# A change to a kernel

A Trainium2 kernel in raw Bass. Each change is traced through the code before it is run; then its result is given, and at the end why.

## The inputs

From the reference program:

~~~python
kernel_name = 'mk_conv_preact_d4_conv_nchw256_r4_baff97'
~~~

The reference program's inputs, by name, type and shape:

~~~text
x: float32 [32, 64, 28, 28]
L0_conv_fc1_w: float32 [16, 64]
L0_conv_fc2_w: float32 [256, 16]
L0_conv_fc2_b: float32 [256]
L0_conv_weight: float32 [4, 64, 64, 3, 3]
L1_conv_weight: float32 [64, 64, 3, 3]
L1_conv_w_scale: float32 [4]
L1_conv_ps_scale_p: float32 [4]
L1_conv_ps_scale_n: float32 [4]
L3_conv_w_proj: float32 [192, 64]
L3_conv_b_proj: float32 [192]
L3_conv_gn_w: float32 [64]
L3_conv_gn_b: float32 [64]
L3_conv_w_out: float32 [64, 64]
L3_conv_b_out: float32 [64]
~~~

## The kernel

This version passes the check below. Parts that the changes do not touch are left out, as marked.

~~~python
from contextlib import ExitStack
import numpy as np
import concourse.bass as bass
from concourse import mybir
B, C, H, W = 32, 64, 28, 28
T = H * W
NP = B // 2
HC = H // 2
CH = HC * W
BANK = 512
HID, KEXP = 16, 4
NG, GC = 4, 16
HP, WP = H + 2, W + 2
FLAT = HP * WP - 2
NH, DK = 4, 16
# ... lines 16 to 21 stand in the diff
F32, BF16, F16 = mybir.dt.float32, mybir.dt.bfloat16, mybir.dt.float16
ALU = mybir.AluOpType
ACT = mybir.ActivationFunctionType
AX = mybir.AxisListType
FIELDS = [
    ("ident", 128), ("pair_mean", 128), ("fold", 64), ("dct", TT),
    ("fc1", 2 * HID), ("fc2", KEXP * 128), ("fc2_b", KEXP),
    ("l1_sw", NG), ("l1_sps", NG), ("l1_sign", 1),
    ("wq", 128), ("wk", 128), ("wv", 128), ("bq", 1), ("bk", 1), ("bv", 128),
    ("gn_w", 1), ("gn_b", 1), ("w_out", C), ("b_out", 1),
# ... lines 32 to 41 left out
ROWS_HM, ROWS_L, ROWS_ALL = DK * 6, DK * 7, DK * 7 + 2
def build(nc, x_in, params, w0_in, w1_in, out):
    ctx = ExitStack()
    with ctx:
        def sb(name, shape, dt=F32):
            return ctx.enter_context(nc.sbuf_tensor(name, shape, dt))
        def sem(name):
            return ctx.enter_context(nc.semaphore(name))
        x = sb("x", [128, NP, T])
        par = sb("par", [128, PARAMS])
        def P(name, rows=128):
            return par[0:rows, AT[name][0]:AT[name][1]]
# ... lines 54 to 57 left out
        gmean = sb("gmean", [128, NP])
# ... lines 59 to 61 left out
        tot = sb("tot", [128, NP])
        root = sb("root", [128, NP])
        tmp = sb("tmp", [128, NP])
        mean1 = sb("mean1", [128, NP])
# ... lines 66 to 72 stand in the diff
            n = int(np.prod(shape[1:])) * mybir.dt.size(dt) // 4
            a = arena[0:shape[0], cut[0]:cut[0] + n]
            cut[0] += n
            assert cut[0] <= ARENA, cut[0]
            if dt is not F32:
                a = a.bitcast(dt)
            names = " ".join("abcde"[:len(shape) - 1])
            if len(shape) > 2:
                a = a.rearrange(f"p ({names}) -> p {names}", **dict(zip("abcde", shape[1:])))
            return a
        w0 = part([128, KEXP, C * 9])
        agg = part([128, C * 9])
        aggd = part([128, 9, 2, C])
        convw = [part([128, 9, 128]) for _ in range(2)]
        pad0 = [part([128, HP, WP]) for _ in range(2)]
# ... lines 88 to 107 left out
        capped = part([128, T], BF16)
        quant = [part([128, NG, T], BF16) for _ in range(4)]
        end1 = cut[0]
        cut[0] = 0
        xn2 = [part([128, T]) for _ in range(2)]
        x_t = [part([TT, NT, 128]) for _ in range(2)]
        row_dct = [part([128, T]) for _ in range(2)]
        row_t = [part([TT, NT, 128]) for _ in range(2)]
        end2 = cut[0]
        cut[0] = 0
        qs = [part([128, NH, T], BF16) for _ in range(4)]
        ks = [part([128, NH, T], BF16) for _ in range(4)]
        vs = [part([TT, NT, NH, 2 * DK]) for _ in range(4)]
        probs = [[part([TT, T]) for _ in range(NH)] for _ in range(2)]
        xs = part([128, T])
        q32 = part([128, T])
        k32 = part([128, T])
# ... lines 125 to 134 stand in the diff
        ps = ctx.enter_context(nc.psum_tensor("ps", [128, 8, BANK], F32))
        def two(bank, cols=CH, rows=slice(0, 128)):
            return ps[rows, bank:bank + 2, 0:cols]
        def halves(a):
            return a.rearrange("p (c n) -> p c n", c=2)
        def xp(p):
            return x[:, bass.ds(p, 1), :].rearrange("p a t -> p (a t)")
        def col(a, p):
            return a[:, bass.ds(p, 1)]
        def lin(f, s0, i, per):
            return f(s0) if i is None else i * (f(s0 + per) - f(s0)) + f(s0)
# ... lines 146 to 178 left out
        s_xs = sem("s_xs")
        s_pool = sem("s_pool")
        s_stack = [sem(f"s_stack{n}") for n in range(2)]
        s_mrow = sem("s_mrow")
        s_s = sem("s_s")
# ... lines 184 to 193 stand in the diff
                    for e in (nc.sync.engine, nc.gpsimd.engine, nc.vector.engine)}
        s_init = sem("s_init")
        block = ctx.enter_context(nc.Block())
        AHEAD = 6
        def has_qk(s):
            return s % 2 == 1 and (s + 3) // 2 < NP
        def has_v(s):
            return s % 2 == 0 and (s + 2) // 2 < NP
        def has_out(s):
# ... lines 203 to 209 stand in the diff
                if has_max(s, u):
                    yield u, "max"
                if u == U_MT and s + 1 < B:
                    yield u, "mt"
                if u == U_Q and has_qk(s):
                    yield u, "q"
                if u == U_K and has_qk(s):
                    yield u, "k"
                if u == U_V and has_v(s):
                    yield u, "v"
                if u == U_OUT and has_out(s):
                    yield u, "out"
        FIRST = ["q", "k", "v"] + ["max"] * NU + ["mt"] + ["q", "k"] + ["max"] * AHEAD
# ... lines 223 to 229 stand in the diff
            return 1 + sum(has_v(t) for t in range(s))
        def n_out(s):
# ... lines 232 to 238 stand in the diff
            for s in range(4):
                step(s, None)
            with eng.Fori(0, STEP_LOOP[1]) as i:
                for j in range(4):
                    step(4 + j, i)
            for s in range(B - 4, B):
                step(s, None)
        def pair_steps(step, eng):
            for p in range(4):
                step(p, None)
            with eng.Fori(0, PAIR_LOOP[1]) as i:
                for j in range(2):
                    step(4 + j, i)
            for p in (NP - 2, NP - 1):
                step(p, None)
        def at_pair(p, i):
            return p if i is None else 2 * i + p
        def wait_apart(eng, semaphore, value):
            eng.wait_ge(semaphore, value)
            if not isinstance(value, int):
                eng.sem_inc(s_passed[eng.engine], 1)
        @block.sync
        def _(sp):
            sp.dma_start(par[:, :], params).then_inc(s_par, 16)
            x_dram = x_in.rearrange("(n i) c h w -> (i c) n (h w)", i=2)
            out_dram = out.rearrange("(n i) c h w -> (i c) n (h w)", i=2)
            for q in range(4):
# ... lines 266 to 269 left out
                if q == 0:
                    sp.dma_start(w0[:, :, :].rearrange("p k n -> p (k n)"), w0_in).then_inc(s_par, 16)
            sp.dma_start(w1_raw.rearrange("p g y n -> p (g y n)"), w1_in).then_inc(s_w1, 16)
            def shift_step(p, i):
                wait_apart(sp, s_split, lin(lambda q: q + 1, p, i, 2))
                for im in range(2):
                    if p >= 1:
                        wait_apart(sp, s_psum1, lin(lambda q: 8 * (q - 1) + 4 * im + 4, p, i, 2))
                    for g in range(NG):
                        for k in range(2):
                            src = split1[im * C + g * GC:im * C + (g + 1) * GC, k, :]
                            over = bass.AP(src.tensor, src.offset, [list(src.ap)[0], [1, 3], [1, FLAT]])
                            sp.dma_start(shifted[im][k * 3 * GC:(k + 1) * 3 * GC, g, 0:FLAT],
                                         over).then_inc(s_shift[im], 16)
            pair_steps(shift_step, sp)
            def stack(im, s, i):
                to = (s + 3) % 4
                for h in range(NH):
                    r = im * C + h * DK
                    qp, kp = q_parts[r:r + DK, :, :], k_parts[r:r + DK, :, :]
                    for part in range(2):
                        rows = slice(part * 3 * DK, (part + 1) * 3 * DK)
                        sp.dma_start(qs[to][rows, h, :],
                                     qp[:, part:part + 1, :].to_broadcast([DK, 3, T])).then_inc(s_stack[im], 16)
                        sp.dma_start(ks[to][rows, h, :], kp[:, :, :]).then_inc(s_stack[im], 16)
# ... lines 295 to 305 stand in the diff
            minus_max(0, -1, None)
# ... lines 307 to 312 stand in the diff
                        wait_apart(sp, s_s, lin(lambda t: NU * t, s, i, 4))
                    stack(0, s, i)
                if has_v(s):
# ... lines 316 to 326 stand in the diff
            l3_steps(l3_dma, sp)
            sp.wait_ge(s_done, NP)
            sp.dma_start(out_dram[:, NP - 1, :], x[:, NP - 1, :]).then_inc(s_out, 16)
            sp.wait_ge(s_out, 16 * NP)
        @block.gpsimd
        def _(pool):
            def low(p, i):
                pool.wait_ge(s_hi, lin(lambda q: q + 1, p, i, 2))
                nc.gpsimd.tensor_tensor(
                    split1[:, 1, :].rearrange("p (y x) -> p y x", y=HP)[:, 1:1 + H, 1:1 + W],
                    xn1[:, :].rearrange("p (y x) -> p y x", y=H),
# ... lines 338 to 386 stand in the diff
            def roots(layer):
                act.wait_ge(s_var, layer + 1)
                nc.scalar.activation(root[:, :], tot[:, :], ACT.Sqrt).then_inc(s_root, 1)
            roots(0)
            act.wait_ge(s_l0v, 3)
            nc.scalar.activation(prob[:, :, :], logit[:, :, :], ACT.Exp).then_inc(s_l0s, 1)
            def l0(p, i):
# ... lines 394 to 396 left out
                nc.scalar.activation(convw[p % 2][:, :, :].rearrange("p (b t) n -> p b (t n)", b=3),
                                     ps[:, 0:3, 0:3 * 128], ACT.Copy).then_inc(s_convw, 1)
            pair_steps(l0, act)
            roots(1)
            def l1(p, i):
# ... lines 402 to 405 left out
                nc.scalar.activation(
                    split1[:, 0, :].rearrange("p (y x) -> p y x", y=HP)[:, 1:1 + H, 1:1 + W],
                    xn1[:, :].rearrange("p (y x) -> p y x", y=H), ACT.Copy).then_inc(s_hi, 1)
                if p >= 1:
                    quantise(p - 1, i)
            def quantise(p, i):
                for u in range(2 * NG):
# ... lines 413 to 415 left out
                    nc.scalar.activation(halves(rounded[u % 4]), two(2 * (u % 2)), ACT.Identity,
                                         bias=magic[:, 0:1], scale=ratio[:, u % NG:u % NG + 1]
# ... lines 418 to 422 left out
            def l2(p, i):
                for k, to in ((0, x_t), (2, row_t)):
                    act.wait_ge(s_t2, lin(lambda q: 4 * q + k + 1, p, i, 2))
                    for b, (t0, t1) in enumerate(((0, 4), (4, NT))):
                        nc.scalar.activation(
                            to[p % 2][:, t0:t1, :].rearrange("p t n -> p (t n)"),
                            ps[0:TT, 4 * (k // 2) + b, 0:(t1 - t0) * 128], ACT.Copy).then_inc(s_e2, 1)
# ... lines 430 to 435 stand in the diff
                    act.wait_ge(s_s, lin(lambda t: NU * t + u + 1, s, i, 4))
                    if s >= 1 or jt >= 2:
# ... lines 438 to 450 stand in the diff
                pe.wait_ge(s_stat, 2 * layer + 1)
                nc.tensor.matmul(ps[:, bank, 0:NP], P("pair_mean"), chan[:, :],
                                 start=True, stop=True).then_inc(s_gmean, 1)
                pe.wait_ge(s_stat, 2 * layer + 2)
                nc.tensor.matmul(ps[:, bank, NP:2 * NP], P("pair_mean"), tot[:, :],
# ... lines 456 to 459 left out
            nc.tensor.matmul(ps[0:2 * HID, 6, 0:NP], P("fc1"), pooled[:, :], start=True, stop=True).then_inc(s_l0t, 1)
            pe.wait_ge(s_l0v, 2)
            for k in range(KEXP):
                last = nc.tensor.matmul(ps[:, 5, k * NP:(k + 1) * NP],
                                        P("fc2", 2 * HID)[:, k * 128:(k + 1) * 128],
# ... lines 465 to 494 left out
            def l1_conv(p, i):
                for im in range(2):
                    pe.wait_ge(s_shift[im], lin(lambda q: 32 * NG * (q + 1), p, i, 2))
# ... lines 498 to 530 left out
            def l2(p, i):
# ... lines 532 to 542 left out
                for t in range(NT):
                    last = nc.tensor.matmul(ps[:, 2 + t // 4, (t % 4) * TT:(t % 4 + 1) * TT],
                                            x_t[q2][:, t, :], P("dct", TT), start=True, stop=True)
# ... lines 546 to 549 left out
                for t in range(NT):
                    last = nc.tensor.transpose(
                        ps[0:TT, 4 + t // 4, (t % 4) * 128:(t % 4 + 1) * 128],
                        row_dct[q2][:, t * TT:(t + 1) * TT], P("ident"))
# ... lines 554 to 557 left out
                for t in range(NT):
                    last = nc.tensor.matmul(ps[:, 6 + t // 4, (t % 4) * TT:(t % 4 + 1) * TT],
                                            row_t[q2][:, t, :], P("dct", TT), start=True, stop=True)
                last.then_inc(s_t2, 1)
# ... lines 562 to 677 stand in the diff
            chain = [0, 0, None]
            def link(ins, apart=False):
                chain[0] += 1
                ins.then_inc(s_dve, 1)
                n = chain[0]
                n = n if chain[2] is None else chain[2] * chain[1] + n
                if apart:
                    wait_apart(dve, s_dve, n)
                else:
                    dve.wait_ge(s_dve, n)
            def stats(p):
                for c in range(2):
                    last = v.bn_stats(bn[:, c, :], halves(xp(p))[:, c, :])
                link(last, apart=True)
                link(v.bn_aggr(mv_pair[:, :], bn[:, :, :].rearrange("p a b -> p (a b)")))
                link(v.tensor_scalar(mv[:, bass.ds(p, 1), :].rearrange("p a b -> p (a b)"), mv_pair[:, :],
                                     1.0, None, ALU.mult))
            def group_stats(layer, mean, var, gm, gr, bank=7):
# ... lines 696 to 700 left out
                v.tensor_tensor(tot[:, :], tot[:, :], var, ALU.add).then_inc(s_stat, 1)
                dve.wait_ge(s_gmean, 2 * layer + 2)
                v.tensor_scalar(tot[:, :], ps[:, bank, NP:2 * NP], EPS, None, ALU.add).then_inc(s_var, 1)
# ... lines 704 to 709 left out
            def normalise(to, p, like=None):
                src = xp(p) if like is None else like(xp(p))
                return v.tensor_scalar(to, src, col(gmean, p), col(grstd, p), ALU.subtract, ALU.mult)
            def looped(step, eng_range, links):
                first, rounds, size = eng_range
# ... lines 715 to 721 left out
            v.memset(aggd[:, :, :, :], 0.0).then_inc(s_init, 1)
            for b in pad0:
                last = v.memset(b[:, :, :], 0.0)
            last.then_inc(s_init, 1)
            dve.wait_ge(s_init, 2)
# ... lines 727 to 732 left out
            v.tensor_tensor(pooled[:, :], dev[:, :], grstd[:, :], ALU.mult).then_inc(s_l0v, 1)
            dve.wait_ge(s_l0t, 1)
            v.tensor_scalar(hid[:, :], ps[0:2 * HID, 6, 0:NP], 0.0, None, ALU.max).then_inc(s_l0v, 1)
# ... lines 736 to 741 left out
            v.tensor_tensor(logit[:, :, :], logit[:, :, :],
                            lmax[:, :].unsqueeze(2).to_broadcast([128, NP, KEXP]), ALU.subtract).then_inc(s_l0v, 1)
# ... lines 744 to 834 left out
            def add_sums(p, i):
                pr = at_pair(p, i)
                dve.wait_ge(s_sum, lin(lambda q: q + 1, p, i, 2))
                v.tensor_tensor(halves(xp(pr)), halves(xp(pr)), two(4 + 2 * (p % 2)), ALU.add).then_inc(s_sumx, 1)
# ... lines 839 to 853 left out
            def l2(p, i):
                pr = at_pair(p, i)
                dve.wait_ge(s_t2, lin(lambda q: 4 * q + 2, p, i, 2))
                for b, (t0, t1) in enumerate(((0, 4), (4, NT))):
                    v.tensor_copy(
                        row_dct[p % 2].rearrange("p (v y) -> p y v", y=H)[:, 4 * t0:4 * t1, :],
                        ps[:, 2 + b, 0:(t1 - t0) * TT].rearrange("p (y v) -> p y v", v=W)).then_inc(s_v2, 1)
# ... lines 861 to 863 left out
                for b, (t0, t1) in enumerate(((0, 4), (4, NT))):
                    xc = xp(pr).rearrange("p (k v) -> p v k", v=W)[:, 4 * t0:4 * t1, :]
                    v.tensor_tensor(xc, xc, ps[:, 6 + b, 0:(t1 - t0) * TT].rearrange("p (v k) -> p v k", k=H),
                                    ALU.add).then_inc(s_v2, 1)
# ... lines 868 to 875 left out
            group_stats(3, mv[:, :, 0], mv[:, :, 1], gmean, grstd)
            link(v.tensor_tensor(mean1[:, :], dev[:, :], grstd[:, :], ALU.mult))
            link(v.tensor_tensor(rstd1[:, :], grstd[:, :], grstd[:, :], ALU.mult))
            link(v.tensor_tensor(rstd1[:, :], rstd1[:, :], mv[:, :, 1], ALU.mult))
            group_stats(4, mean1[:, :], rstd1[:, :], shift3, scale3)
            link(v.tensor_scalar(scale3[:, :], scale3[:, :], P("gn_w"), None, ALU.mult))
# ... lines 882 to 988 stand in the diff
    def put(name, value, rows=slice(0, 128)):
        par[rows, AT[name][0]:AT[name][1]] = value
    def diag2(m):
# ... lines 992 to 995 left out
    put("ident", np.eye(128, dtype=f))
# ... lines 997 to 1002 left out
    put("dct", np.kron(np.eye(4, dtype=f), d.T), slice(0, TT))
    put("fc1", diag2(a["L0_conv_fc1_w"].T))
# ... lines 1005 to 1016 left out
    put("bq", np.tile(b[:, 0].reshape(C), 2)[:, None])
    put("bk", np.tile(b[:, 1].reshape(C), 2)[:, None])
    put("bv", np.broadcast_to(np.tile(b[:, 2].reshape(C), 2), (128, 128)))
# ... lines 1020 to 1024 left out
    put("b_out", np.tile(a["L3_conv_b_out"], 2)[:, None])
# ... lines 1026 to 1030 left out
def kernel(**inputs):
# ... lines 1032 to 1037 left out
    args = [nc.dram_tensor(n, v.shape, mybir.dt.from_np(v.dtype), kind="ExternalInput").ap()
            for n, v in arrays.items()]
    args.append(nc.dram_tensor("out", (B, C, H, W), F32, kind="ExternalOutput").ap())
# ... lines 1041 to 1043 left out
~~~

## The check

Each version is built for the chip and then run in the instruction-level simulator with its race detector on. The run must end, and the outputs must be finite and agree with the reference within bounds. A version can fail by a data race, a semaphore race, a deadlock, NaN or inf, wrong values, a read of memory that it has not written, or a refusal by the build. The simulator fills memory that was never written with NaN and refuses most reads of bytes that still belong to an earlier tile.

## Change 1, to the kernel above

~~~diff
--- before.py
+++ after.py
@@ -16,6 +16,7 @@
 TT = 4 * W
 NT = T // TT
 NU = NT * NH
+DEN_ROWS = 28
 EPS = 1e-5
 MAGIC = 1.5 * 2.0**23
 QN, QP, QW = -128.0, 127.0, 3.0
@@ -66,7 +67,7 @@
         rstd1 = sb("rstd1", [128, NP])
         scale3 = sb("scale3", [128, NP])
         shift3 = sb("shift3", [128, NP])
-        ARENA = 128 * 1024 // 4
+        ARENA = 134 * 1024 // 4
         arena = sb("arena", [128, ARENA])
         cut = [0]
         def part(shape, dt=F32):
@@ -125,10 +126,15 @@
         rest = part([128, T])
         q_parts = part([128, 3, T], BF16)
         k_parts = part([128, 3, T], BF16)
-        mx = [part([TT, NU]) for _ in range(2)]
+        mx = [part([TT, 2, NU]) for _ in range(2)]
+        unit_max = part([NU, TT])
         negm = part([NU, 2, TT], BF16)
         heads = [part([128, T]) for _ in range(2)]
+        den_packed = part([NH * DEN_ROWS, T // DEN_ROWS])
+        den_row = part([NH, T])
         den = part([128, T])
+        q_bias = part([128, 1])
+        half_b_out = part([128, 1])
         proj = part([128, T])
         gate = part([128, T])
         end3 = cut[0]
@@ -184,10 +190,13 @@
         s_exp = sem("s_exp")
         s_pv = sem("s_pv")
         s_acc = sem("s_acc")
+        s_packed = sem("s_packed")
+        s_recip = sem("s_recip")
+        s_row = sem("s_row")
+        s_den = sem("s_den")
         s_head = sem("s_head")
         s_m = sem("s_m")
         s_mf = sem("s_mf")
-        s_gexp = sem("s_gexp")
         s_gate = sem("s_gate")
         s_done = sem("s_done")
         s_passed = {e: sem(f"s_passed_{e}".replace(".", "_"))
@@ -203,7 +212,7 @@
             return s % 2 == 0 and s >= 2
         def has_max(s, v):
             return s + 1 + (v + AHEAD) // NU < B
-        U_Q, U_K, U_V, U_OUT, U_ACC = 2, 5, 5, 9, 3
+        U_Q, U_K, U_V, U_ACC, U_RECIP, U_OUT = 2, 5, 5, 3, 8, 19
         U_MT = NU - AHEAD - 1
         def others(s):
             for u in range(NU):
@@ -223,7 +232,7 @@
         def n_others(s):
             return len(FIRST) + sum(len(list(others(t))) for t in range(s))
         def taken(s, what):
-            return n_others(s) + [w for _, w in others(s)].index(what) + 1
+            return 2 * (n_others(s) + [w for _, w in others(s)].index(what) + 1)
         def n_qk(s):
             return 2 + sum(has_qk(t) for t in range(s))
         def n_v(s):
@@ -232,7 +241,7 @@
             return sum(has_out(t) for t in range(s))
         STACK_DMAS = 6 * NH
         def n_pool(s):
-            return 9 * n_qk(s) + n_out(s)
+            return 9 * n_qk(s) + 2 * n_out(s)
         STEP_LOOP = 4, B // 4 - 2, 4
         PAIR_LOOP = 4, NP // 2 - 3, 2
         def l3_steps(step, eng):
@@ -295,11 +304,11 @@
                     sp.dma_start(qs[to][ROWS_HM:ROWS_L, h, :], qp[:, 2, :]).then_inc(s_stack[im], 16)
                     sp.dma_start(ks[to][ROWS_HM:ROWS_L, h, :], kp[:, 0, :]).then_inc(s_stack[im], 16)
             def minus_max(n, s, i):
-                wait_apart(sp, s_mf, FIRST.index("mt") + 1 if s < 0 else lin(lambda t: taken(t, "mt"), s, i, 4))
+                wait_apart(sp, s_mf, 2 * (FIRST.index("mt") + 1) if s < 0 else lin(lambda t: taken(t, "mt"), s, i, 4))
                 for k in range(2):
                     sp.dma_start(qs[n % 4][ROWS_L + k:ROWS_L + k + 1, :, :].rearrange("p h t -> p (h t)"),
                                  negm[:, k, :]).then_inc(s_mrow, 16)
-            sp.wait_ge(s_init, 3)
+            sp.wait_ge(s_init, 4)
             sp.wait_ge(s_pool, 9)
             stack(0, -3, None)
             stack(1, -2, None)
@@ -307,6 +316,8 @@
             sp.wait_ge(s_pool, 18)
             stack(0, -1, None)
             def l3_dma(s, i):
+                if s + 1 < B:
+                    minus_max((s + 1) % 4, s, i)
                 if has_qk(s):
                     wait_apart(sp, s_pool, lin(lambda t: n_pool(t) + 9, s, i, 4))
                     if s >= 1:
@@ -316,11 +327,9 @@
                     if s >= 1:
                         wait_apart(sp, s_s, lin(lambda t: NU * t, s, i, 4))
                     stack(1, s, i)
-                if s + 1 < B:
-                    minus_max((s + 1) % 4, s, i)
-                if has_out(s):
-                    p = s // 2 - 1
-                    wait_apart(sp, s_done, lin(lambda t: t // 2, s, i, 4))
+                if s % 2 == 1 and s >= 3:
+                    p = (s - 3) // 2
+                    wait_apart(sp, s_done, lin(lambda t: (t - 1) // 2, s, i, 4))
                     pr = p if i is None else 2 * i + p
                     sp.dma_start(out_dram[:, bass.ds(pr, 1), :].rearrange("c n t -> c (n t)"),
                                  xp(pr)).then_inc(s_out, 16)
@@ -338,49 +347,83 @@
                     split1[:, 0, :].rearrange("p (y x) -> p y x", y=HP)[:, 1:1 + H, 1:1 + W],
                     ALU.subtract).then_inc(s_split, 1)
             pair_steps(low, pool)
-            def split(n0, k0, i, per, dma_done):
-                n = n0
+            def split(n, k0, dma_done, between=(lambda: None,) * 3):
                 for k, (full, to) in enumerate(((q32, q_parts), (k32, k_parts))):
                     wait_apart(pool, s_mf, k0(k))
                     if k == 0 and dma_done is not None:
                         for im in range(2):
                             wait_apart(pool, s_stack[im], dma_done)
                     nc.gpsimd.tensor_copy(to[:, 0, :], full[:, :]).then_inc(s_pool, 1)
-                    pool.wait_ge(s_pool, n(1))
+                    pool.wait_ge(s_pool, n(4 * k + 1))
                     nc.gpsimd.tensor_tensor(rest[:, :], full[:, :], to[:, 0, :], ALU.subtract).then_inc(s_pool, 1)
-                    wait_apart(pool, s_pool, n(2))
+                    if k == 0:
+                        between[0]()
+                    wait_apart(pool, s_pool, n(4 * k + 2))
                     nc.gpsimd.tensor_copy(to[:, 1, :], rest[:, :]).then_inc(s_pool, 1)
-                    pool.wait_ge(s_pool, n(3))
+                    pool.wait_ge(s_pool, n(4 * k + 3))
                     nc.gpsimd.tensor_tensor(to[:, 2, :], rest[:, :], to[:, 1, :], ALU.subtract).then_inc(s_pool, 1)
-                    pool.wait_ge(s_pool, n(4))
-                    n = (lambda f: lambda k: f(k + 4))(n)
+                    between[k + 1]()
+                    wait_apart(pool, s_pool, n(4 * k + 4))
             def add_xs(p):
                 nc.gpsimd.tensor_tensor(xp(p), xp(p), xs[:, :], ALU.add).then_inc(s_pool, 1)
             for p in range(2):
                 pool.wait_ge(s_xs, p + 1)
                 add_xs(p)
                 pool.wait_ge(s_pool, 9 * p + 1)
-                split(lambda k: 9 * p + 1 + k, lambda k: (FIRST.index("mt") + 1) * p + k + 1, None, 4,
+                split(lambda k: 9 * p + 1 + k, lambda k: 2 * ((FIRST.index("mt") + 1) * p + k + 1),
                       None if p == 0 else 16 * STACK_DMAS)
+            def spread(img, n):
+                wait_apart(pool, s_acc, n)
+                pool.dma_start(den_packed[:, :], heads[img % 2][DK:128:2 * DK, :]).then_inc(s_packed, 16)
+            def gather(n):
+                wait_apart(pool, s_recip, n)
+                pool.dma_start(den_row[:, :], den_packed[:, :]).then_inc(s_row, 16)
+            def fan_out(n16, before):
+                wait_apart(pool, s_row, n16)
+                if not isinstance(before, int) or before > 0:
+                    wait_apart(pool, s_head, before)
+                src = den_row[:, :]
+                (row, _), (step, cols) = list(src.ap)
+                pool.dma_start(den[:, :], bass.AP(src.tensor, src.offset, [[row, NH], [0, 2 * DK], [step, cols]])
+                               ).then_inc(s_den, 16)
+            def divide(img, n16):
+                a = heads[img % 2][:, :]
+                pool.wait_ge(s_den, n16)
+                nc.gpsimd.tensor_tensor(a, a, den[:, :], ALU.mult).then_inc(s_head, 1)
             def l3_pool(s, i):
+                num = lin(lambda t: t, s, i, 4)
+                num16 = lin(lambda t: 16 * t, s, i, 4)
+                between = [lambda: spread(s - 1, num), lambda: gather(num), lambda: fan_out(num16, lin(lambda t: t - 1, s, i, 4))]
+                if s == 0:
+                    between = [lambda: None] * 3
                 if has_qk(s):
                     p = (s + 3) // 2
-                    pool.wait_ge(s_xs, lin(lambda t: n_qk(t) + 1, s, i, 4))
+                    wait_apart(pool, s_xs, lin(lambda t: n_qk(t) + 1, s, i, 4))
                     add_xs(p if i is None else 2 * i + p)
                     pool.wait_ge(s_pool, lin(lambda t: n_pool(t) + 1, s, i, 4))
                     split(lambda k: lin(lambda t: n_pool(t) + 1 + k, s, i, 4),
-                          lambda k: lin(lambda t: taken(t, "qk"[k]), s, i, 4), i, 4,
-                          lin(lambda t: 16 * STACK_DMAS * ((t + 3) // 2), s, i, 4))
+                          lambda k: lin(lambda t: taken(t, "qk"[k]), s, i, 4),
+                          lin(lambda t: 16 * STACK_DMAS * ((t + 3) // 2), s, i, 4), between)
+                else:
+                    for f in between:
+                        f()
+                if s >= 1:
+                    divide(s - 1, num16)
                 if has_out(s):
                     out_step(lambda k: lin(lambda t: n_pool(t) + k, s, i, 4),
                              lin(lambda t: t // 2, s, i, 4),
                              s // 2 - 1 if i is None else 2 * i + s // 2 - 1)
             def out_step(n, k, p):
-                pool.wait_ge(s_gate, k)
-                nc.gpsimd.tensor_tensor(proj[:, :], proj[:, :], gate[:, :], ALU.mult).then_inc(s_pool, 1)
-                pool.wait_ge(s_pool, n(1))
-                nc.gpsimd.tensor_tensor(xp(p), xp(p), proj[:, :], ALU.add).then_inc(s_done, 1)
+                wait_apart(pool, s_gate, k)
+                nc.gpsimd.tensor_tensor(xp(p), xp(p), proj[:, :], ALU.add).then_inc(s_pool, 1)
+                nc.gpsimd.tensor_tensor(gate[:, :], proj[:, :], gate[:, :], ALU.mult).then_inc(s_pool, 1)
+                wait_apart(pool, s_pool, n(2))
+                nc.gpsimd.tensor_tensor(xp(p), xp(p), gate[:, :], ALU.add).then_inc(s_done, 1)
             l3_steps(l3_pool, pool)
+            spread(B - 1, B)
+            gather(B)
+            fan_out(16 * B, B - 1)
+            divide(B - 1, 16 * B)
             out_step(lambda k: n_pool(B) + k, NP, NP - 1)
         @block.scalar
         def _(act):
@@ -430,6 +473,28 @@
             pair_steps(l2, act)
             roots(3)
             roots(4)
+            def take_q(filled):
+                act.wait_ge(s_m, filled)
+                nc.scalar.activation(halves(q32), two(6), ACT.Identity, bias=q_bias[:, 0:1],
+                                     scale=DK**0.5).then_inc(s_mf, 2)
+            def take_k(filled):
+                act.wait_ge(s_m, filled)
+                nc.scalar.activation(halves(k32), two(6), ACT.Identity, bias=P("bk"), scale=1.0).then_inc(s_mf, 2)
+            def take_out(filled):
+                act.wait_ge(s_m, filled)
+                nc.scalar.activation(halves(proj), two(6), ACT.Identity, bias=half_b_out[:, 0:1],
+                                     scale=0.5).then_inc(s_mf, 2)
+                act.wait_ge(s_mf, filled)
+                nc.scalar.activation(gate[:, :], proj[:, :], ACT.Tanh).then_inc(s_gate, 1)
+            def take_heads(img, pv):
+                act.wait_ge(s_pv, pv)
+                nc.scalar.activation(halves(heads[img % 2]), two(4), ACT.Copy).then_inc(s_acc, 1)
+            act.wait_ge(s_init, 4)
+            take_q(2)
+            take_k(4)
+            act.wait_ge(s_pool, 9)
+            take_q(2 * FIRST.index("mt") + 4)
+            take_k(2 * FIRST.index("mt") + 6)
             def l3(s, i):
                 for u in range(NU):
                     jt, h = divmod(u, NH)
@@ -438,13 +503,21 @@
                         act.wait_ge(s_pv, lin(lambda t: NT * t + jt - 1, s, i, 4))
                     nc.scalar.activation(halves(probs[(s + jt) % 2][h]), two(2 * (u % 2), rows=slice(0, TT)),
                                          ACT.Exp).then_inc(s_exp, 1)
-                    if u == U_OUT + 5 and has_out(s):
-                        gate_exp(lin(lambda t: taken(t, "out"), s, i, 4))
-            def gate_exp(k):
-                act.wait_ge(s_mf, k)
-                nc.scalar.activation(gate[:, :], proj[:, :], ACT.Exp, scale=-1.0).then_inc(s_gexp, 1)
+                    if u == U_ACC and s >= 1:
+                        take_heads(s - 1, lin(lambda t: NT * t, s, i, 4))
+                    if u == U_Q and has_qk(s):
+                        act.wait_ge(s_pool, lin(n_pool, s, i, 4))
+                        take_q(lin(lambda t: taken(t, "q"), s, i, 4))
+                    if u == U_K and has_qk(s):
+                        take_k(lin(lambda t: taken(t, "k"), s, i, 4))
+                    if u == U_OUT and has_out(s):
+                        if s > 2:
+                            act.wait_ge(s_done, lin(lambda t: t // 2 - 1, s, i, 4))
+                        take_out(lin(lambda t: taken(t, "out"), s, i, 4))
             l3_steps(l3, act)
-            gate_exp(n_others(B) + 1)
+            take_heads(B - 1, NT * B)
+            act.wait_ge(s_done, NP - 1)
+            take_out(2 * n_others(B) + 2)
         @block.tensor
         def _(pe):
             def group_stats(layer, bank=7):
@@ -562,116 +635,124 @@
             pair_steps(l2, pe)
             group_stats(3)
             group_stats(4)
-            def free_banks(n):
-                pe.wait_ge(s_mf, n)
-            def max_unit(img, v):
+            def free_banks(what, before, n):
+                early = what == "max" and before in ("max", "v", "mt")
+                return n - 1 if early else n, n
+            def max_unit(img, v, free, between=lambda: None):
                 h, it = divmod(v, NT)
                 for c in range(2):
-                    last = nc.tensor.matmul(ps[0:TT, 6 + c, 0:CH], qs[img % 4][0:ROWS_L, h, it * TT:(it + 1) * TT],
-                                            ks[img % 4][0:ROWS_L, h, c * CH:(c + 1) * CH], start=True, stop=True)
-                last.then_inc(s_m, 1)
-            def max_t(img):
-                nc.tensor.transpose(ps[0:NU, 6, 0:TT], mx[img % 2][:, :], P("ident", TT)[:, 0:TT]).then_inc(s_m, 1)
-            def qk_product(name):
+                    pe.wait_ge(s_mf, free[c])
+                    nc.tensor.matmul(ps[0:TT, 6 + c, 0:CH], qs[img % 4][0:ROWS_L, h, it * TT:(it + 1) * TT],
+                                     ks[img % 4][0:ROWS_L, h, c * CH:(c + 1) * CH], start=True, stop=True
+                                     ).then_inc(s_m, 1)
+                    if c == 0:
+                        between()
+            def max_t(img, free):
+                pe.wait_ge(s_mf, free[0])
                 for c in range(2):
-                    last = nc.tensor.matmul(ps[:, 6 + c, 0:CH], P(name), xs[:, c * CH:(c + 1) * CH],
-                                            start=True, stop=True)
-                last.then_inc(s_m, 1)
-            def v_product():
-                for t in range(NT):
-                    last = nc.tensor.matmul(ps[0:TT, 6 + t // 4, (t % 4) * 128:(t % 4 + 1) * 128],
-                                            xs[:, t * TT:(t + 1) * TT], P("wv"), start=True, stop=True)
-                last.then_inc(s_m, 1)
-            def out_product():
+                    nc.tensor.transpose(ps[0:NU, 6 + c, 0:TT], mx[img % 2][:, c, :],
+                                        P("ident", TT)[:, 0:TT]).then_inc(s_m, 1)
+            def qk_product(name, free):
+                if free[0] is not None:
+                    pe.wait_ge(s_mf, free[0])
+                for c in range(2):
+                    nc.tensor.matmul(ps[:, 6 + c, 0:CH], P(name), xs[:, c * CH:(c + 1) * CH],
+                                     start=True, stop=True).then_inc(s_m, 1)
+            def v_product(free):
+                pe.wait_ge(s_mf, free[0])
+                for b, (t0, t1) in enumerate(((0, 4), (4, NT))):
+                    for t in range(t0, t1):
+                        last = nc.tensor.matmul(ps[0:TT, 6 + b, (t - t0) * 128:(t - t0 + 1) * 128],
+                                                xs[:, t * TT:(t + 1) * TT], P("wv"), start=True, stop=True)
+                    last.then_inc(s_m, 1)
+            def out_product(free):
+                pe.wait_ge(s_mf, free[0])
                 for c in range(2):
                     for im in range(2):
                         last = nc.tensor.matmul(ps[im * C:(im + 1) * C, 6 + c, 0:CH], P("w_out"),
                                                 heads[im][:, c * CH:(c + 1) * CH], start=True, stop=True)
-                last.then_inc(s_m, 1)
-            def weigh(s, jt):
-                for c in range(2):
-                    for h in range(NH):
-                        last = nc.tensor.matmul(ps[32 * h:32 * h + 32, 4 + c, 0:CH], vs[s % 4][:, jt, h, :],
-                                                probs[(s + jt) % 2][h][:, c * CH:(c + 1) * CH],
-                                                start=(jt == 0), stop=(jt == NT - 1),
-                                                tile_position=(0, 32 * h))
-                last.then_inc(s_pv, 1)
-            n = 0
+                    last.then_inc(s_m, 1)
+            def scores(s, u, c):
+                jt, h = divmod(u, NH)
+                return nc.tensor.matmul(
+                    ps[0:TT, 2 * (u % 2) + c, 0:CH], ks[s % 4][0:ROWS_ALL, h, jt * TT:(jt + 1) * TT],
+                    qs[s % 4][0:ROWS_ALL, h, c * CH:(c + 1) * CH], start=True, stop=True)
+            def weigh(s, jt, c):
+                for h in range(NH):
+                    last = nc.tensor.matmul(ps[32 * h:32 * h + 32, 4 + c, 0:CH], vs[s % 4][:, jt, h, :],
+                                            probs[(s + jt) % 2][h][:, c * CH:(c + 1) * CH],
+                                            start=(jt == 0), stop=(jt == NT - 1),
+                                            tile_position=(0, 32 * h))
+                if c == 1:
+                    last.then_inc(s_pv, 1)
+            def first(k, f, *args):
+                f(*args, free_banks(FIRST[k], FIRST[k - 1], 2 * k))
             pe.wait_ge(s_xs, 1)
-            for name in ("wq", "wk"):
-                if n:
-                    free_banks(n)
-                qk_product(name)
-                n += 1
-            free_banks(n)
-            v_product()
-            n += 1
+            k_mt = FIRST.index("mt")
+            qk_product("wq", [None])
+            first(1, qk_product, "wk")
+            first(2, v_product)
             pe.wait_ge(s_stack[0], 16 * STACK_DMAS)
             for v in range(NU):
-                free_banks(n)
-                max_unit(0, v)
-                n += 1
-            free_banks(n)
-            max_t(0)
-            n += 1
+                first(3 + v, max_unit, 0, v)
+            first(k_mt, max_t, 0)
             pe.wait_ge(s_xs, 2)
-            for name in ("wq", "wk"):
-                free_banks(n)
-                qk_product(name)
-                n += 1
+            first(k_mt + 1, qk_product, "wq")
+            first(k_mt + 2, qk_product, "wk")
             pe.wait_ge(s_stack[1], 16 * STACK_DMAS)
             for v in range(AHEAD):
-                free_banks(n)
-                max_unit(1, v)
-                n += 1
+                first(k_mt + 3 + v, max_unit, 1, v)
             def l3(s, i):
+                todo = list(others(s))
+                kinds = [w for _, w in todo]
+                before = [list(others(s - 1))[-1][1] if s else FIRST[-1]] + kinds if s + 1 < B else kinds
+                def weigh_now(u):
+                    jt, h = divmod(u, NH)
+                    if h % 2 == 0 or (jt == 0 and s == 0):
+                        return
+                    if jt == 0:
+                        weigh(s - 1, NT - 1, h // 2)
+                    else:
+                        if u == NH + 1 and s >= 1:
+                            pe.wait_ge(s_acc, lin(lambda t: t, s, i, 4))
+                        weigh(s, jt - 1, h // 2)
                 n = 0
-                todo = list(others(s))
                 for u in range(NU):
-                    jt, h = divmod(u, NH)
                     if u == 0:
                         pe.wait_ge(s_mrow, lin(lambda t: 32 * (t + 1), s, i, 4))
                     if s > 0 or u >= 2:
                         pe.wait_ge(s_exp, lin(lambda t: NU * t + u - 1, s, i, 4))
-                    for c in range(2):
-                        last = nc.tensor.matmul(
-                            ps[0:TT, 2 * (u % 2) + c, 0:CH], ks[s % 4][0:ROWS_ALL, h, jt * TT:(jt + 1) * TT],
-                            qs[s % 4][0:ROWS_ALL, h, c * CH:(c + 1) * CH], start=True, stop=True)
-                    last.then_inc(s_s, 1)
-                    if h == 2:
-                        if jt >= 1:
-                            if jt == 1 and s >= 1:
-                                pe.wait_ge(s_acc, lin(lambda t: t, s, i, 4))
-                            pe.wait_ge(s_exp, lin(lambda t: NU * t + NH * jt, s, i, 4))
-                            weigh(s, jt - 1)
-                        elif s >= 1:
-                            pe.wait_ge(s_exp, lin(lambda t: NU * t, s, i, 4))
-                            weigh(s - 1, NT - 1)
+                    scores(s, u, 0)
+                    if not has_max(s, u):
+                        scores(s, u, 1).then_inc(s_s, 1)
+                        weigh_now(u)
                     for what in [w for at, w in todo if at == u]:
-                        free_banks(lin(lambda t: n_others(t) + n, s, i, 4))
+                        free = [lin(lambda t, f=f: 2 * n_others(t) + f, s, i, 4)
+                                for f in free_banks(what, before[n], 2 * n)]
                         if what == "max":
                             img, v = s + 1 + (u + AHEAD) // NU, (u + AHEAD) % NU
                             if v == 0:
                                 pe.wait_ge(s_stack[s % 2], lin(lambda t: 16 * STACK_DMAS * ((t + 2) // 2 + 1), s, i, 4))
-                            max_unit(img, v)
+                            max_unit(img, v, free, lambda: weigh_now(u))
+                            scores(s, u, 1).then_inc(s_s, 1)
                         elif what == "mt":
-                            max_t(s + 1)
+                            max_t(s + 1, free)
                         elif what in "qk":
                             if what == "q":
                                 pe.wait_ge(s_xs, lin(lambda t: n_qk(t) + 1, s, i, 4))
-                            qk_product("w" + what)
+                            qk_product("w" + what, free)
                         elif what == "v":
-                            v_product()
+                            v_product(free)
                         else:
                             pe.wait_ge(s_head, lin(lambda t: t, s, i, 4))
-                            out_product()
+                            out_product(free)
                         n += 1
             l3_steps(l3, pe)
             pe.wait_ge(s_exp, NU * B)
-            weigh(B - 1, NT - 1)
+            for c in range(2):
+                weigh(B - 1, NT - 1, c)
             pe.wait_ge(s_head, B)
-            free_banks(n_others(B))
-            out_product()
+            out_product([2 * n_others(B)])
         @block.vector
         def _(dve):
             v = nc.vector
@@ -882,107 +963,82 @@
             link(v.tensor_tensor(shift3[:, :], shift3[:, :], scale3[:, :], ALU.mult))
             link(v.tensor_scalar(shift3[:, :], shift3[:, :], -1.0, P("gn_b"), ALU.mult, ALU.add))
             link(v.tensor_tensor(scale3[:, :], scale3[:, :], grstd[:, :], ALU.mult))
+            link(v.tensor_tensor(tot[:, :], gmean[:, :], scale3[:, :], ALU.mult))
+            link(v.tensor_tensor(shift3[:, :], shift3[:, :], tot[:, :], ALU.subtract))
+            v.tensor_scalar(q_bias[:, :], P("bq"), DK**0.5, None, ALU.mult)
+            v.tensor_scalar(half_b_out[:, :], P("b_out"), 0.5, None, ALU.mult).then_inc(s_init, 1)
             for k in ks:
                 v.memset(k[96:128, :, :], 1.0)
             for a in vs:
                 last = v.memset(a[:, :, :, :], 1.0)
             last.then_inc(s_init, 1)
-            def tokens(p, k):
-                dve.wait_ge(s_init, 3)
-                link(v.tensor_scalar(xs[:, :], xp(p), col(gmean, p), col(scale3, p), ALU.subtract, ALU.mult))
-                v.tensor_scalar(xs[:, :], xs[:, :], col(shift3, p), None, ALU.add).then_inc(s_xs, 1)
-            def take_max(img, u, n):
-                v.tensor_reduce(mx[img % 2][:, u:u + 1], two(6, rows=slice(0, TT)), AX.XY, ALU.max).then_inc(s_mf, 1)
+            dve.wait_ge(s_init, 4)
+            def tokens(p):
+                v.tensor_scalar(xs[:, :], xp(p), col(scale3, p), col(shift3, p), ALU.mult, ALU.add).then_inc(s_xs, 1)
+            def take_max(img, u, filled):
+                for c in range(2):
+                    dve.wait_ge(s_m, filled(c + 1))
+                    v.tensor_reduce(mx[img % 2][:, c, u:u + 1], ps[0:TT, 6 + c, 0:CH], AX.X,
+                                    ALU.max).then_inc(s_mf, 1)
             def take_mt():
-                m = ps[0:NU, 6, 0:TT]
-                link(v.tensor_scalar(negm[:, 0, :], m, -1.0, None, ALU.mult))
-                v.scalar_tensor_tensor(negm[:, 1, :], m, -1.0, negm[:, 0, :], ALU.mult,
-                                       ALU.subtract).then_inc(s_mf, 1)
-            def take_q():
-                v.tensor_scalar(halves(q32), two(6), P("bq"), DK**0.5, ALU.add, ALU.mult).then_inc(s_mf, 1)
-            def take_k():
-                v.tensor_scalar(halves(k32), two(6), P("bk"), None, ALU.add).then_inc(s_mf, 1)
+                link(v.tensor_copy(unit_max[:, :], ps[0:NU, 6, 0:TT]))
+                link(v.tensor_tensor(unit_max[:, :], unit_max[:, :], ps[0:NU, 7, 0:TT], ALU.max))
+                link(v.tensor_scalar(negm[:, 0, :], unit_max[:, :], -1.0, None, ALU.mult))
+                v.scalar_tensor_tensor(negm[:, 1, :], unit_max[:, :], -1.0, negm[:, 0, :], ALU.mult,
+                                       ALU.subtract).then_inc(s_mf, 2)
             def take_v(a, b):
-                for im, to in enumerate((a, b)):
-                    bias = P("bv", TT)[:, im * C:(im + 1) * C].rearrange("p (h d) -> p h d", h=NH)
-                    for t in range(NT):
-                        last = v.tensor_tensor(
-                            to[:, t, :, 0:DK],
-                            ps[0:TT, 6 + t // 4, (t % 4) * 128 + im * C:(t % 4) * 128 + (im + 1) * C].rearrange(
-                                "p (h d) -> p h d", h=NH), bias, ALU.add)
-                last.then_inc(s_mf, 1)
-            def take_out():
-                v.tensor_scalar(halves(proj), two(6), P("b_out"), None, ALU.add).then_inc(s_mf, 1)
-            def sigmoid(k):
-                dve.wait_ge(s_gexp, k)
-                link(v.tensor_scalar(gate[:, :], gate[:, :], 1.0, None, ALU.add))
-                v.reciprocal(gate[:, :], gate[:, :]).then_inc(s_gate, 1)
-            def take_heads(img, pv, acc):
-                dve.wait_ge(s_pv, pv)
-                a = heads[img % 2]
-                v.tensor_copy(halves(a), two(4)).then_inc(s_acc, 1)
-                wait_apart(dve, s_acc, acc)
-                link(v.stream_shuffle(den[:, :], a[:, :], [DK + d % DK for d in range(2 * DK)]))
-                link(v.reciprocal(den[:, :], den[:, :]))
-                v.tensor_tensor(a[:, :], a[:, :], den[:, :], ALU.mult).then_inc(s_head, 1)
-            n = 0
-            tokens(0, 0)
-            for k, what in enumerate(FIRST):
-                if k == FIRST.index("mt") + 1:
-                    dve.wait_ge(s_pool, 1)
-                    dve.wait_ge(s_m, FIRST.index("v") + 1)
-                    tokens(1, 1)
-                n += 1
-                if what == "q" and k > 0:
-                    dve.wait_ge(s_pool, 9)
-                dve.wait_ge(s_m, n)
-                if what == "max":
-                    j = k - 3 if k < FIRST.index("mt") else k - 3 - NU - 3
-                    take_max(0 if k < FIRST.index("mt") else 1, j, n)
-                else:
-                    {"q": take_q, "k": take_k, "mt": take_mt, "v": lambda: take_v(vs[0], vs[1])}[what]()
+                for k, (t0, t1) in enumerate(((0, 4), (4, NT))):
+                    for im, to in enumerate((a, b)):
+                        bias = P("bv", TT)[:, im * C:(im + 1) * C].rearrange("p (h d) -> p h d", h=NH)
+                        src = ps[0:TT, 6 + k, 0:(t1 - t0) * 128].rearrange("p (t i h d) -> p i t h d", i=2, h=NH, d=DK)
+                        last = v.tensor_tensor(to[:, t0:t1, :, 0:DK], src[:, im],
+                                               bias.unsqueeze(1).to_broadcast([TT, t1 - t0, NH, DK]), ALU.add)
+                last.then_inc(s_mf, 2)
+            def reciprocals(n16):
+                dve.wait_ge(s_packed, n16)
+                v.reciprocal(den_packed[:, :], den_packed[:, :]).then_inc(s_recip, 1)
+            k_mt = FIRST.index("mt")
+            tokens(0)
+            dve.wait_ge(s_m, 6)
+            take_v(vs[0], vs[1])
+            for u in range(NU):
+                take_max(0, u, lambda c: 2 * (3 + u) + c)
+            dve.wait_ge(s_pool, 1)
+            tokens(1)
+            dve.wait_ge(s_m, 2 * k_mt + 2)
+            take_mt()
+            for u in range(AHEAD):
+                take_max(1, u, lambda c: 2 * (k_mt + 3 + u) + c)
             def l3(s, i):
                 todo = list(others(s))
                 n = 0
                 for u in range(NU):
                     if u == 0 and has_qk(s):
                         dve.wait_ge(s_pool, lin(lambda t: n_pool(t), s, i, 4))
-                        dve.wait_ge(s_m, lin(lambda t: n_others(t), s, i, 4))
+                        dve.wait_ge(s_m, lin(lambda t: 2 * n_others(t), s, i, 4))
                         p = (s + 3) // 2
-                        tokens(p if i is None else 2 * i + p, None)
+                        tokens(p if i is None else 2 * i + p)
                     for what in [w for at, w in todo if at == u]:
+                        filled = lambda c, n=n: lin(lambda t: 2 * (n_others(t) + n) + c, s, i, 4)
                         n += 1
-                        dve.wait_ge(s_m, lin(lambda t: n_others(t) + n, s, i, 4))
                         if what == "max":
-                            take_max(s + 1 + (u + AHEAD) // NU, (u + AHEAD) % NU, n)
+                            take_max(s + 1 + (u + AHEAD) // NU, (u + AHEAD) % NU, filled)
                         elif what == "mt":
+                            dve.wait_ge(s_m, filled(2))
                             dve.wait_ge(s_mrow, lin(lambda t: 32 * (t + 1), s, i, 4))
                             take_mt()
-                        elif what == "q":
-                            take_q()
-                        elif what == "k":
-                            take_k()
                         elif what == "v":
+                            dve.wait_ge(s_m, filled(2))
                             take_v(vs[(s + 2) % 4], vs[(s + 3) % 4])
-                        else:
-                            if s > 2:
-                                dve.wait_ge(s_done, lin(lambda t: t // 2 - 1, s, i, 4))
-                            take_out()
-                    if u == U_ACC and s >= 1:
-                        take_heads(s - 1, lin(lambda t: NT * t, s, i, 4), lin(lambda t: t, s, i, 4))
-                    if u == U_OUT + 7 and has_out(s):
-                        sigmoid(lin(lambda t: t // 2, s, i, 4))
+                    if u == U_RECIP and s >= 1:
+                        reciprocals(lin(lambda t: 16 * t, s, i, 4))
             for s in range(4):
                 l3(s, None)
             looped(l3, STEP_LOOP, LINKS3)
             for s in range(B - 4, B):
                 l3(s, None)
-            take_heads(B - 1, NT * B, B)
-            dve.wait_ge(s_m, n_others(B) + 1)
-            dve.wait_ge(s_done, NP - 1)
-            take_out()
-            sigmoid(NP)
-LINKS3 = 4 * 1 + 4 * 2 + 2 * 1 + 2 * 1
+            reciprocals(16 * B)
+LINKS3 = 4 * 3
 def pack(a):
     f = np.float32
     par = np.zeros((128, PARAMS), f)
~~~

### Trace

**Step 1. The hunks in order.**
- `DEN_ROWS = 28`, and `ARENA` goes to 134 KiB.
- `mx` becomes `[TT, 2, NU]`. New buffers: `unit_max`, `den_packed` [112, 28], `den_row` [4, 784], `q_bias`, `half_b_out`.
- New semaphores `s_packed`, `s_recip`, `s_row`, `s_den`; `s_gexp` goes.
- `U_OUT` = 19, `U_RECIP` = 8. `taken` doubles, and `n_pool` counts 2 per out.
- sync: `minus_max` moves first, `s_init` wait becomes 4, output DMA moves to odd steps.
- gpsimd: `split` takes callbacks. New `spread`, `gather`, `fan_out`, `divide`; `out_step` has three operations.
- scalar: takes q, k, out and heads; tanh replaces exp.
- tensor: banks 6 and 7 are freed one at a time, `scores` and `weigh` are halved.
- vector: `tokens` is one instruction, `take_max` works per bank, `take_mt` uses two banks, `take_v` is merged, `LINKS3` = 12.

**Step 2. Space.** Phase 3 in bytes: `qs`, `ks`, `probs` 3 × 25088; `vs` 14336; `xs`, `q32`, `k32`, `rest` 12544; parts 9408; `mx`, `unit_max`, `negm` 1344; `heads` 6272; `den_packed` 112; `den_row` and `den` 6272; two columns 8; `proj` and `gate` 6272. The sum is 131832, above the old 131072 and below 137216. With `x` (50176) the total is 187392, leaving about 25 KB of the 208 KiB for `par` and the small tensors. `par`'s printed fields need about 6 KB. It fits.

**Step 3. Is `s_mf` now a semaphore race, with two engines raising it?** Scalar adds 2 for q, k, out; vector adds 1+1 for a max and 2 for mt and v. `free_banks` gives `n - 1` only for a max after max, v or mt, all vector items. Every other item waits for the full `n`, so a scalar item starts after all earlier increments, and nothing follows until its +2 lands. After v or mt, `n - 1` is met only by the +2. First trips: q→2, k→4, v→6, last max→62, mt→64, q→66, k→68. These match `take_q(2 * 31 + 4)`, `take_k(2 * 31 + 6)`, the pool's `2 * (32 * p + k + 1)` and sync's 64. No value has two possible meanings.

**Step 4. `before` at the edges.** For s = 0 it starts from `FIRST[-1]` = max; for 1 to 30 the last item of step s-1 is max at u = 27. At s = 30 max ends at u = 21 with mt behind it. Step 31 has no items. The lists stay as long as `todo`.

**Step 5. Banks 6 and 7.** Bank 6 is refilled once `s_mf` shows its reduce done, while vector reads bank 7: different banks. `take_max` waits `filled(1)`, then `filled(2)`. `max_t` raises `s_m` twice, and `take_mt` waits `filled(2)`; its `tensor_tensor` has one PSUM input. The wait on `s_mrow` protects `negm`.

**Step 6. Scores, weigh and `probs`.** At u = 5 the wait gives `s_exp` ≥ 28s+4, so all four heads of jt 0 are ready for `weigh(s, 0, 0)`; at u = 1 the wait is 28s, enough for `weigh(s-1, 6, 0)`. The second half comes at u = 7 or u = 3, and only that raises `s_pv`. An exp at jt waits `7s + jt - 1`, covering the weigh that read that buffer, issued by u = 4jt-1. `take_heads(s-1)` waits 7s, reached at u = 3; PE reuses bank 4 at u = 5 and bank 5 at u = 7, after `s_acc` ≥ s. Heads occupy separate quadrants, so each `start` clears only its own bits.

**Step 7. Could scalar and PE block each other?** At u = 2, PE issues max, then `scores(s,2,1)`, then the q product. Scalar runs exp 2, then `take_q`. The max at u = 3 waits on it; nothing closes a circle. At u = 19 the out product comes after both score halves and waits `s_head` ≥ s.

**Step 8. The denominator chain.** The ones in `vs[..., 16:32]` put the sums on rows 32h+16 to 32h+31; `heads[...][DK:128:2 * DK, :]` takes 16, 48, 80, 112. Packed row 28h+k holds 28 values, and `den_row` restores head h. `fan_out` steps partitions in dim 0 only and repeats with step 0; a repeated source is allowed, as the Trainium skill states in its DMA page ("A source may repeat"). Reuse: `den_packed` is rewritten after the pool saw `s_row`; `den_row` after `s_den`; `den` after `s_head` ≥ s-1. At s = 1 that value is the integer 0 and is skipped, since nothing read `den`. The same page requires the full completion count between dependent DMAs; 16s on `s_packed`, `s_row` and `s_den` gives it with one transfer in flight each.

**Step 9. `heads` reuse.** `heads[0]` is rewritten in step s+1 (s even). Scalar's `take_out` in step s waited for `s_m` of the out product, which itself waited `s_head` ≥ s. Both reader and divider are ordered.

**Step 10. Deadlock through pool and sync.** At s = 3 vector's `reciprocals` waits `s_packed` 48. Pool's `spread` stands behind q's `s_mf` and `s_stack` ≥ 3 × 384. The third stack for im = 1 is `stack(1, 2)`, issued after mt of step 2. That precedes step 3, so no cycle. PE at s = 29 needs 16 stacks of im = 1: 1 + 15 = 16. Sync's output wait at s = 3 needs `s_done` 1, from step 2. At s = 31 it needs 15, and pair 15 follows after the loop.

**Step 11. Pool counts.** A split is n(1) to n(8) after `add_xs`, 9 in all. `rest` is rewritten after n(4). `out_step` adds 2 and waits n(2), covering both the first x addition and the product. Scalar rewrites `proj` and `gate` after `s_done` ≥ s/2-1; the tail uses 15.

**Step 12. Arithmetic.** x·scale3 + (shift3 − gmean·scale3) equals the old form; `tot`'s earlier readers finished before `scale3`. 4q + 4bq matches. y/2 + y/2·tanh(y/2) equals y·sigmoid(y). Tanh and exp share a table set.

**Step 13. Initialisation and shapes.** `s_init` is raised by `aggd`, `pad0`, `half_b_out`, `vs`: 4. Scalar waits 4 before its first arena write. `tokens` overwrites `xs` after `s_pool` and `s_m`. `take_v` has three free dims: t, h, d; column t·128 + im·64 + h·16 + d agrees with the old slices. The DVE notes give `tensor_tensor` three 3-D patterns, which is enough if partitions are not counted; the output's t and h steps also merge (4 × 32 = 128). `take_mt` has three links, so four steps give 12. The DMA shape differences resemble the kept `negm` copy, [28, 112] into [1, 3136].

**Step 14. Weighing.** No fault has been found. The riskiest new access is the shared `s_mf` with early release of bank 6; `early = what == "max" and before in ("max", "v", "mt")` closes it. Remaining risk lies in builder limits on register waits and access patterns. The forecast is a pass.

Verdict before the run: it passes the check (chance of passing: 83 in 100).

### Result

The version passed the check.

## Why change 1 passed

A near version failed with a data race:

~~~text
RaceCondition: Single-core race (core 0)
WRITE(arena) without proper synchronization with prior op READ(arena) which is Pool instruction #52, but this WRITE is only synchronized with Pool instructions through #50. The current op is SDMA packets on SWDGE queue 0 (qPoolDynamic) engines 4,5,6,7 (#5 on engine 0).
Prior Instruction I-772 :  PL TensorTensor wait:S[s_den]>=16 out=[dt.float32@arena_set+28224:[[34304, 128], [1, 784]]] in=[dt.float32@arena_set+28224:[[34304, 128], [1, 784]], dt.float32@arena_set+30604:[[34304, 128], [1, 784]]] op=AluOpType.mult  update:S[s_head]++1
[cut]
~~~

From that version to this one:

~~~diff
--- before.py
+++ after.py
@@ -379,6 +379,8 @@
                 wait_apart(pool, s_recip, n)
                 pool.dma_start(den_row[:, :], den_packed[:, :]).then_inc(s_row, 16)
-            def fan_out(n16):
+            def fan_out(n16, before):
                 wait_apart(pool, s_row, n16)
+                if not isinstance(before, int) or before > 0:
+                    wait_apart(pool, s_head, before)
                 src = den_row[:, :]
                 (row, _), (step, cols) = list(src.ap)
@@ -392,5 +394,5 @@
                 num = lin(lambda t: t, s, i, 4)
                 num16 = lin(lambda t: 16 * t, s, i, 4)
-                between = [lambda: spread(s - 1, num), lambda: gather(num), lambda: fan_out(num16)]
+                between = [lambda: spread(s - 1, num), lambda: gather(num), lambda: fan_out(num16, lin(lambda t: t - 1, s, i, 4))]
                 if s == 0:
                     between = [lambda: None] * 3
@@ -421,5 +423,5 @@
             spread(B - 1, B)
             gather(B)
-            fan_out(16 * B)
+            fan_out(16 * B, B - 1)
             divide(B - 1, 16 * B)
             out_step(lambda k: n_pool(B) + k, NP, NP - 1)
~~~

The new reuse that could most easily break is `den`. `divide` reads it with a Pool compute instruction, and the next step's `fan_out` overwrites it with a DMA from the same queue. Issue order does not close that pair. The GPSIMD page says that completion gates what waits on an instruction's semaphore and does not hold back the next Pool instruction.

The near version shows the gap. I-772 waits `S[s_den]>=16` and updates `s_head`, so it is `divide` for image 0, issued in step 1. Its input at offset 30604 is `den`: heads start at 28224, then 1568 + 28 + 784 elements follow. The message calls it Pool instruction #52, while the writing DMA was synchronized only through #50. The write is very likely the `fan_out` of step 2, whose only wait there was `s_row`. At step 2 that chain (`s_acc`, `s_packed`, `s_recip`, `s_row`) does not include `s_head`.

The passing version adds `wait_apart(pool, s_head, before)` with `before` = s-1: 1 at s = 2, and `B - 1` = 31 in the tail. Each `divide` raises `s_head` once, so s-1 means that every earlier `divide` has finished. At s = 1 the value is 0 and the wait is skipped, since nothing has read `den`. The deciding rule comes from the skill page and the message together.

On a chip. No chip run of this version is shown, and a pass in the simulator leaves that open.

The trace in hindsight. The forecast was right. Step 8 decided it: "`den` after `s_head` ≥ s-1", with the skip at s = 1, is exactly the wait that the near version lacks. Step 14 named the `s_mf` sharing as the riskiest access instead, which no run shown tested separately.

Step 4, "The lists stay as long as `todo`", is false: `before` has one more entry than `todo` while `s + 1 < B`. The indexing is still right, as `before[n]` is the predecessor.

Step 13, "Scalar waits 4 before its first arena write", is false: `convw` and `split1` are written earlier. The wait precedes its first write to the third phase's buffers.

The pass settles the builder doubts in steps 13 and 14 about DMA shapes, access patterns and register waits. Step 13 supported the shapes only by likeness to the `negm` copy.

To carry over. When a Pool compute instruction's operand buffer is refilled by a DMA issued from the Pool queue, look for a wait or an explicit drain that shows that instruction finished before the refill, such as the wait on its own completion semaphore here; queue order does not give it, and at step 2 the DMA chain's other semaphores did not either.
